# A change to a kernel

A Trainium2 kernel in raw Bass. Each change is traced through the code before it is run; then its result is given, and at the end why.

## The inputs

From the reference program:

~~~python
kernel_name = 'mk_hybrid_d2_jaxref_r4_2a8d07'
~~~

The reference program's inputs, by name, type and shape:

~~~text
L0_attn_a_x: float32 [2, 2048, 256]
L0_attn_a_W_in: float32 [256, 512]
L0_attn_a_W_xproj: float32 [256, 128]
L0_attn_a_W_dt: float32 [64, 256]
L0_attn_a_b_dt: float32 [256]
L0_attn_a_W_out: float32 [256, 256]
L0_attn_a_b_out: float32 [256]
L0_attn_a_W_res: float32 [256, 32]
L0_attn_a_A_log: float32 [16]
L0_attn_b_attn_W: float32 [256, 512]
L0_attn_b_attn_b: float32 [512]
L0_attn_b_freq_W: float32 [512, 64]
L0_attn_b_freq_b: float32 [64]
L0_attn_b_out_W: float32 [128, 256]
L0_attn_b_out_b: float32 [256]
L0_attn_b_proj_W: float32 [256, 256]
L0_attn_b_proj_b: float32 [256]
L0_attn_b_identity: float32 [256]
L0_ffn_slot_init: float32 [64, 256]
L0_ffn_w1: float32 [512, 128]
L0_ffn_b1: float32 [128]
L0_ffn_w2: float32 [128, 64]
L0_ffn_b2: float32 [64]
L0_ffn_tau: float32 [1]
L0_ffn_Wih: float32 [768, 256]
L0_ffn_Whh: float32 [768, 256]
L0_ffn_bih: float32 [768]
L0_ffn_bhh: float32 [768]
L0_ffn_wq: float32 [256, 64]
L0_ffn_bq: float32 [64]
L0_ffn_wk: float32 [256, 64]
L0_ffn_bk: float32 [64]
L0_ffn_wv: float32 [256, 256]
L0_ffn_bv: float32 [256]
L0_ffn_ln_g: float32 [256]
L0_ffn_ln_b: float32 [256]
L0_ffn_wvp: float32 [256, 256]
L0_ffn_bvp: float32 [256]
L0_ffn_wo: float32 [256, 256]
L0_ffn_bo: float32 [256]
L1_attn_a_W_in: float32 [1024, 256]
L1_attn_a_conv_w: float32 [512, 4]
L1_attn_a_conv_b: float32 [512]
L1_attn_a_k_ssm: float32 [512, 1024]
L1_attn_a_D_skip: float32 [512]
L1_attn_a_W_out: float32 [256, 512]
L1_attn_b_Wq: float32 [256, 256]
L1_attn_b_Wk: float32 [256, 256]
L1_attn_b_Wv: float32 [256, 256]
L1_attn_b_Wo: float32 [256, 256]
L1_ffn_W1: float32 [1024, 256]
L1_ffn_b1: float32 [1024]
L1_ffn_W2: float32 [256, 1024]
L1_ffn_b2: float32 [256]
~~~

## The kernel

This version passes the check below. Parts that the changes do not touch are left out, as marked.

~~~python
import numpy as np
from contextlib import ExitStack
import concourse.bass as bass
from concourse import mybir
F32 = mybir.dt.float32
I32 = mybir.dt.int32
ACT = mybir.ActivationFunctionType
ALU = mybir.AluOpType
AX = mybir.AxisListType
P = 128
B, T, D = 2, 2048, 256
NT = B * T // P
TB = T // P
# ... lines 14 to 27 left out
    def sb(self, name, shape, dt=F32):
        return self.stack.enter_context(self.nc.sbuf_tensor(f"{self.name}_{name}", shape, dt))
    def ps(self, name, shape):
        return self.stack.enter_context(self.nc.psum_tensor(f"{self.name}_{name}", shape, F32))
    def sem(self, name):
        self.sems.append(self.nc.alloc_semaphore(f"{self.name}_{name}"))
        return self.sems[-1]
# ... lines 35 to 59 left out
def layernorm_phase(nc, env, name, natural=None):
    G, U = 4, 8
    x, xnT = env["x"], env["xnT"]
    with Phase(nc, name) as ph:
# ... lines 64 to 81 left out
        with nc.Block() as block:
            @block.vector
            def _(dve):
# ... lines 85 to 91 left out
                with dve.Fori(0, turns) as i:
                    for s in range(2):
# ... lines 94 to 97 left out
                        if natural is not None:
                            dve.wait_ge(natural_done, i * 2 + s + 1)
                        for g in range(G):
                            nc.vector.tensor_scalar(xn[:, s, g, :], x[:, bass.ds((i * 2 + s) * G + g, 1), :],
                                                    mvs[:, s, g, 0:1], mvs[:, s, g, 1:2],
                                                    ALU.subtract, ALU.mult).then_inc(xn_done, 1)
            @block.scalar
            def _(act):
# ... lines 106 to 108 left out
                nc.scalar.activation(lnv[:, :], mv[:, :, 1], ACT.Ln, bias=env["ln_eps"][:, 0:1]).then_inc(ln_done, 1)
                act.wait_ge(ln_done, 1)
                nc.scalar.activation(rstd[:, :], lnv[:, :], ACT.Exp, scale=-0.5).then_inc(rstd_done, 1)
# ... lines 112 to 131 left out
            if natural is not None:
# ... lines 133 to 136 left out
                        for s in range(2):
                            pool.wait_ge(xn_done, (i * 2 + s) * G + G)
                            nc.gpsimd.tensor_copy(natural[:, bass.ds((i * 2 + s) * G, G), :], xn[:, s, :, :]).then_inc(natural_done, 1)
# ... lines 140 to 147 stand in the diff
H_START = 0.01
def scan_inputs_phase(nc, env):
    ins, xnT, table, gate = env["ins"], env["xnT"], env["table"], env["gate"]
    TURNS = TB
    DH = P
    TU = T // 4
    with Phase(nc, "prep") as ph:
        w_in = ph.sb("w_in", [P, KD, 2 * D])
        w_xp = ph.sb("w_xp", [P, KD, R + 4 * N])
        w_res = ph.sb("w_res", [P, KD, 2 * N])
        w_rep = ph.sb("w_rep", [P, KD, 6, N, E])
        w_dt = ph.sb("w_dt", [R, D])
        b_dt = ph.sb("b_dt", [1, D])
        zero = ph.sb("zero", [PAD, 2 * D])
# ... lines 162 to 164 left out
        rT = ph.sb("rT", [R, B, P])
# ... lines 166 to 170 left out
        dts = ph.sb("dts", [P, B, E, 2, J])
# ... lines 172 to 188 left out
        scratch = env["scratch"]
        with nc.Block() as block:
# ... lines 191 to 222 left out
            def _(pe):
# ... lines 224 to 226 left out
                with pe.Fori(0, TURNS) as i:
# ... lines 228 to 246 left out
                    for b in range(B):
                        for q in range(6):
                            dst = (p_t0[b * N * E:(b + 1) * N * E, q, :] if q < 4 else p_t1[b * N * E:(b + 1) * N * E, q - 4, :])
# ... lines 250 to 260 left out
            def _(act):
# ... lines 262 to 264 left out
                with act.Fori(0, TURNS // 2) as pair:
                    for s in range(2):
# ... lines 267 to 287 left out
                        nc.scalar.activation(big[:, :], e[:, :], ACT.Ln, bias=env["ones"][:, 0:1]).then_inc(log_done, 1)
                for u in range(T // TU):
                    act.wait_ge(unit_done, 4 * u + 4)
                    nc.scalar.activation(xrs[:, :], xsq[:, :], ACT.Ln, scale=2.0 ** 40).then_inc(root_done, 1)
                    act.wait_ge(root_done, 2 * u + 1)
                    nc.scalar.activation(xrs[:, :], xrs[:, :], ACT.Exp, scale=-0.5, bias=env["unit_bias"][:, 0:1]).then_inc(root_done, 1)
            @block.vector
            def _(dve):
                dve.sem_inc(dts_done, 2)
                with dve.Fori(0, TURNS // 2) as pair:
                    for s in range(2):
# ... lines 299 to 316 left out
                        nc.vector.scalar_tensor_tensor(
                            dts[:, :, :, 0, :].rearrange("p b e j -> p (b e) j"), p_dt[:, :].rearrange("p (f j) -> p f j", j=J), 0.0,
                            big[:, :].rearrange("p (f j) -> p f j", j=J), ALU.max, ALU.add).then_inc(poly_done, 1)
                        dve.wait_ge(poly_done, i * 8 + 8)
                        dve.wait_ge(silu_done, (i + 1) * 3 + 1)
                        nc.vector.tensor_tensor(
                            dts[:, :, :, 1, :].rearrange("p b e j -> p (b e) j"), dts[:, :, :, 0, :].rearrange("p b e j -> p (b e) j"),
                            xin[:, s, :, :].rearrange("p b (e j) -> p (b e) j", j=J), ALU.mult).then_inc(dts_done, 1)
                dve.wait_ge(tab_copied, 2 * TURNS + 2)
                for u in range(T // TU):
                    xr = [table[:, u * TU:(u + 1) * TU, 2 + c] for c in range(2)]
                    if u:
                        dve.wait_ge(soft_done, 2 * u)
                    nc.vector.tensor_scalar(xr0[:, :], xr[0], EPS_PHASE, None, ALU.add).then_inc(unit_done, 1)
                    nc.vector.tensor_tensor(xsq[:, :], xr[1], xr[1], ALU.mult).then_inc(unit_done, 1)
                    dve.wait_ge(unit_done, 4 * u + 2)
                    nc.vector.tensor_tensor(xrs[:, :], xr0[:, :], xr0[:, :], ALU.mult).then_inc(unit_done, 1)
                    dve.wait_ge(unit_done, 4 * u + 3)
                    nc.vector.tensor_tensor(xsq[:, :], xsq[:, :], xrs[:, :], ALU.add).then_inc(unit_done, 1)
# ... lines 336 to 384 stand in the diff
            engine.sem_inc(counts[1][who], FINAL[who] - (len(order) - order.index(first)))
# ... lines 386 to 391 stand in the diff
                sp.dma_start(y_mask[:, :], ins["c_y_mask"]).then_inc(const, 16)
                sp.dma_start(mean_mat[:, :], ins["c_mean"]).then_inc(const, 16)
                sp.dma_start(h_start[:, :], ins["c_h_start"]).then_inc(const, 16)
                a_src = ins["L0_attn_a_A_log"].unsqueeze(1).to_broadcast([N, E])
                for b in range(B):
                    sp.dma_start(a_log[b * N * E:(b + 1) * N * E, :], a_src).then_inc(const, 16)
# ... lines 398 to 498 stand in the diff
                pe.wait_ge(start, 3)
                def carrier(par, slot):
                    for q in range(4):
                        rows = slice(32 * q, 32 * q + 32)
                        last = nc.tensor.matmul(p_car[slot][rows, 0:2], mean_mat[rows, :], hs[rows, :], start=False, stop=True)
                    last.then_inc(counts[par]["pe"], 1)
                def epsilon(slot, start=True):
# ... lines 506 to 523 stand in the diff
                            epsilon(1 - slot)
# ... lines 525 to 531 stand in the diff
                epsilon(0, start=False)
            @block.scalar
            def _(act):
                nc.scalar.preload_act_table_set(EXP_LN)
                act.wait_ge(const, 16 * 5)
                act.wait_ge(start, 3)
                nc.scalar.activation(a_pos[:, :], a_log[:, :], ACT.Exp).then_inc(a_ready, 1)
# ... lines 539 to 697 stand in the diff
        w_out = ph.sb("w_out", [P, KD, D])
        b_out = ph.sb("b_out", [1, D])
        yt = ph.sb("yt", [P, 2, KD, P])
        p_o = [ph.ps(f"p_o{s}", [P, 512]) for s in range(2)]
        loaded, yt_done, o_done, added = ph.sem("loaded"), ph.sem("yt_done"), ph.sem("o_done"), ph.sem("added")
        with nc.Block() as block:
# ... lines 704 to 708 left out
            def _(act):
                with act.Fori(0, NT // 2) as i:
                    for s in range(2):
                        act.wait_ge(o_done, i * 2 + s + 1)
                        nc.scalar.activation(yt[:, s, :, :], gated[:, :, bass.ds((i * 2 + s) * P, P)], ACT.Copy).then_inc(yt_done, 1)
# ... lines 714 to 732 left out
def recurrence_layer(nc, env):
    layernorm_phase(nc, env, "ln_a")
    with Phase(nc, "rec") as ph:
        env["table"] = ph.sb("table", [P, T + PAD, 6])
        env["gate"] = ph.sb("gate", [P, 2, B, T])
# ... lines 738 to 740 left out
SLOTS, TOPK = 64, 8
DQ, DH = D // 4, D // 2
# ... lines 743 to 746 left out
        self.sem, self.names = sem, names.split()
    def after(self, engine, name):
        engine.wait_ge(self.sem, self.names.index(name) + 1)
# ... lines 750 to 760 left out
def route_phase(nc, env, name):
    ins, xnT, xn, alphaT = env["ins"], env["xnT"], env["xn"], env["alphaT"]
    G = 4
    with Phase(nc, name) as ph:
        w1 = ph.sb("w1", [P, 2 * KD, DH])
# ... lines 766 to 782 left out
        inv = ph.sb("inv", [P, 2, G])
        alpha = ph.sb("alpha", [P, 2, G, SLOTS])
# ... lines 785 to 796 left out
        taken = ph.sem("taken")
        chain = Chain(first, "abs_tau tau mean mean_copied bias bias1")
        turns_a, turns_b = NT // G // 2, TB // G // 2
        with nc.Block() as block:
# ... lines 801 to 821 left out
            def _(pe):
# ... lines 823 to 834 left out
                with pe.Fori(0, turns_a) as i:
# ... lines 836 to 842 left out
                    for s in range(2):
# ... lines 844 to 846 left out
                        for g in range(G):
                            dst = p_l[s][:, g * SLOTS:(g + 1) * SLOTS]
# ... lines 849 to 937 left out
def slot_phase(nc, env, name):
    ins, slots, sums, values = env["ins"], env["slots"], env["slot_sums"], env["slot_values"]
    W = {"wihT": ("c_WihT", 3 * D), "whhT": ("c_WhhT", 3 * D), "wq": ("L0_ffn_wq", DQ), "wk": ("L0_ffn_wk", DQ),
         "wv": ("L0_ffn_wv", D), "wvp": ("L0_ffn_wvp", D), "wo": ("L0_ffn_wo", D)}
    with Phase(nc, name) as ph:
# ... lines 943 to 948 left out
        denom, inv = ph.sb("denom", [P, 1]), ph.sb("inv", [P, 1])
        si, siT, sT = ph.sb("si", [P, D]), ph.sb("siT", [P, KD, P]), ph.sb("sT", [P, KD, P])
        rz, t1, t2, n_, s_new, snT = (ph.sb("rz", [P, 2 * D]), ph.sb("t1", [P, D]), ph.sb("t2", [P, D]), ph.sb("n", [P, D]),
# ... lines 952 to 961 left out
        DMAS = len(W) + 8 + KD
        with nc.Block() as block:
# ... lines 964 to 1022 left out
                def op(name, out, in_, func, **kw):
                    chain.before(act, name)
                    nc.scalar.activation(out, in_, func, **kw).then_inc(done, 1)
# ... lines 1026 to 1044 left out
            def _(dve):
                dve.wait_ge(loaded, 16 * DMAS)
                def op(name, build):
                    chain.before(dve, name)
                    build().then_inc(done, 1)
                def tt(name, out, a, b, alu):
                    op(name, lambda: nc.vector.tensor_tensor(out, a, b, alu))
# ... lines 1052 to 1129 left out
GT = 512
NG = B * T // GT
# ... lines 1132 to 1135 left out
def mix_start_phase(nc, env):
    ins, xnT, parts, mix, mix_bias = env["ins"], env["xnT"], env["parts"], env["mix"], env["mix_bias"]
    with Phase(nc, "mix0") as ph:
# ... lines 1139 to 1153 left out
        taken = ph.sem("taken")
        chain = Chain(first, "wide freq wT_p wT prod prod_copied lead bias_p bias_copied")
        DMAS = 4 + 3 * KD + 2 * KD + 2
# ... lines 1157 to 1234 left out
def mix_levels_phase(nc, env):
    ins, parts, mix, mix_bias, q_out = env["ins"], env["parts"], env["mix"], env["mix_bias"], env["q_out"]
    GP = GT // P
    W = D + 2 * NF
    with Phase(nc, "mix") as ph:
        sel = ph.sb("sel", [P, 2, P])
        g = ph.sb("g", [P, 2, GT])
        turns, off, red, arg, sc = (ph.sb(n, [P, 2, GT]) for n in ("turns", "off", "red", "arg", "sc"))
        zb = ph.sb("zb", [P, 2, GP, W])
        big, inv = ph.sb("big", [P, 2, GP]), ph.sb("inv", [P, 2, GP])
# ... lines 1245 to 1248 left out
        loaded, taken = ph.sem("loaded"), ph.sem("taken")
# ... lines 1250 to 1253 left out
        with nc.Block() as block:
# ... lines 1255 to 1259 left out
            def _(pe):
                def freqs(level, j, m):
                    slot, b = j % 2, j // (NG // B)
# ... lines 1263 to 1271 left out
                def products(j, m):
# ... lines 1273 to 1294 left out
            def _(act):
                def bias(j, m):
# ... lines 1297 to 1458 left out
def ternary_phase(nc, env, name):
    ins, x, xnT = env["ins"], env["x"], env["xnT"]
    GP = GT // P
    with Phase(nc, name) as ph:
# ... lines 1463 to 1466 left out
        sums, scale, minus = ph.sb("sums", [P, 2]), ph.sb("scale", [P, 2]), ph.sb("minus", [P, 2])
# ... lines 1468 to 1520 left out
                def op(name, build):
                    chain.before(dve, name)
                    build().then_inc(first, 1)
                op("scale", lambda: nc.vector.tensor_scalar(scale[:, :], p_h[0][:, 0:2], 0.5 / (D * DFF), 0.5 * EPS_TERNARY, ALU.mult, ALU.add))
# ... lines 1525 to 1541 left out
CT = CH // P
TAPS = 4
KT = 1024
NB = 256
BT = NB // P
BLOCKS = T // NB
KB = KT // NB
LAGS = KB + 1
RING = LAGS
DV = 320
def long_filter_phase(nc, env):
    ins, spectra, forward = env["ins"], env["filter_spectra"], env["forward"]
    with Phase(nc, "filter") as ph:
# ... lines 1555 to 1559 left out
        with nc.Block() as block:
# ... lines 1561 to 1587 left out
            def _(dve):
                dve.wait_ge(loaded, 64)
                nc.vector.tensor_tensor(taps[0:1, 0, :], taps[0:1, 0, :], skip[:, :], ALU.add).then_inc(skip_added, 1)
                for l in range(LAGS):
                    dve.wait_ge(k_copied, 4 * min(l + 1, KB))
                    for mt in range(2):
                        for c in range(2):
                            minus = (mt + c) % 2 == 0
                            dst, shifted = spectra[:, l, mt, c, :], k_spec[:, max(l - 1, 0), mt, 1 - c, :]
# ... lines 1597 to 1602 left out
def convolution_phase(nc, env):
    ins, x, xnT = env["ins"], env["x"], env["xnT"]
    G, forward, inverse = env["filter_spectra"], env["forward"], env["inverse"]
    STEPS = range(-1, BLOCKS + 2)
    HALO = TAPS - 1
    with Phase(nc, "conv") as ph:
# ... lines 1609 to 1617 left out
        gate = ph.sb("gate", [P, CT, NB])
# ... lines 1619 to 1627 left out
        taken = ph.sem("taken")
        DMAS = 3 + CT
# ... lines 1630 to 1815 left out
HEADS, HD = 16, 16
THETA = 10000.0
PARTS = 3
HG = 4
# ... lines 1820 to 1824 left out
def attention_inputs_phase(nc, env):
    ins, xnT, v, scratch = env["ins"], env["xnT"], env["v"], env["qk_scratch"]
    GP = GT // P
# ... lines 1828 to 1833 left out
        t1, t2, rot, rest = (ph.sb(n, [P, 2, GT]) for n in ("t1", "t2", "rot", "rest"))
# ... lines 1835 to 1840 left out
        last_done, xt_done, v_done, v_copied, taken = (ph.sem(n) for n in ("last_done", "xt_done", "v_done", "v_copied", "taken"))
# ... lines 1842 to 1919 left out
def attention_phase(nc, env):
    ins, v, out, scratch = env["ins"], env["v"], env["attended"], env["qk_scratch"]
    CHUNKS = T // GT
    GP = GT // P
    UNITS = HG * TB
    STEPS = [(c, kt) for c in range(CHUNKS) for kt in range(GP * (c + 1))]
# ... lines 1926 to 1936 left out
        mask_in = ph.sb("mask_in", [P, 2, P])
# ... lines 1938 to 1945 left out
        inv = ph.sb("inv", [P, GP, HG])
# ... lines 1947 to 1953 left out
        taken = ph.sem("taken")
# ... lines 1955 to 1961 left out
                def load(s, it):
                    b, hg = it // (GROUPS // B), it % (GROUPS // B)
                    for w, dst in enumerate((qT[s], kT[s])):
                        for n, term in enumerate(TERMS):
                            src = scratch[w, bass.ds(b, 1), term[w], bass.ds(hg * (HG * HD), HG * HD), :] if not isinstance(it, int) else \
                                scratch[w, b:b + 1, term[w], hg * HG * HD:(hg + 1) * HG * HD, :]
                            sp.dma_start(dst[n * HD:(n + 1) * HD, :, :], src.rearrange("o (h d) t -> d (o h) t", d=HD)).then_inc(qk_in[s], 16)
# ... lines 1969 to 2253 left out
    token, odd, half = np.arange(NB), np.arange(2), np.arange(NB // 2)
# ... lines 2255 to 2274 left out
def program(nc, env):
    with ExitStack() as stack:
# ... lines 2277 to 2279 left out
        env["scratch"] = nc.dram_tensor("scan_scratch", (B, T + PAD, 2 * D), F32, kind="Internal").ap()
        env["qk_scratch"] = nc.dram_tensor("qk_scratch", (2, B, PARTS, D, T), BF16, kind="Internal").ap()
# ... lines 2282 to 2294 left out
~~~

## The check

Each version is built for the chip and then run in the instruction-level simulator with its race detector on. The run must end, and the outputs must be finite and agree with the reference within bounds. A version can fail by a data race, a semaphore race, a deadlock, NaN or inf, wrong values, a read of memory that it has not written, or a refusal by the build. The simulator fills memory that was never written with NaN and refuses most reads of bytes that still belong to an earlier tile.

## Change 1, to the kernel above

~~~diff
--- before.py
+++ after.py
@@ -140,8 +140,8 @@
 N, R = 16, 64
 E = 4
 J = D // E
-C8 = 8
-PAD = 2 * C8
+CS = 32
+PAD = 2 * CS
 EPS_PHASE = 1e-10
 EPS_MAG = 1e-8
 LN2 = float(np.log(2.0))
@@ -336,49 +336,48 @@
                     dve.wait_ge(root_done, 2 * u + 2)
                     nc.vector.tensor_tensor(xr[0], xr0[:, :], xrs[:, :], ALU.mult).then_inc(soft_done, 1)
                     nc.vector.tensor_tensor(xr[1], xr[1], xrs[:, :], ALU.mult).then_inc(soft_done, 1)
-DVE_STEP = ["t", "c0", "t2", "w0", "r2", "w1", "sq0", "sq1", "n2", "uw0", "uw1", "h0", "h1", "hp", "nh", "A0", "lm", "dl", "dot", "el", "al", "arg", "pk"]
-ACT_STEP = ["l", "M", "E", "ln2", "L1", "rsq", "R", "th2", "l2", "inv", "lnh", "nsq", "ru", "lnn", "rs", "cm", "k2"]
-POOL_STEP = ["c1", "bx", "bxe", "A1", "PK", "u"]
+DVE_STEP = ["c", "w", "sq", "r2", "n2", "bx0", "bx1", "uw0", "uw1", "h0", "h1", "nh", "lm", "G", "dl", "dot", "s", "V0", "V1"]
+ACT_STEP = ["al", "l", "M", "ln2", "E", "L1", "rsq", "R", "th2", "l2", "inv", "lnh", "nsq", "lnn", "rs", "eG", "cm"]
 PE_STEP = ["carrier", "y"]
-STEPS = {"dve": (DVE_STEP, "h0"), "act": (ACT_STEP, "l2"), "pool": (POOL_STEP, "A1"), "pe": (PE_STEP, "carrier")}
+STEPS = {"dve": (DVE_STEP, "h0"), "act": (ACT_STEP, "l2"), "pe": (PE_STEP, "carrier")}
 def scan_phase(nc, env):
     ins, table, gate, gated = env["ins"], env["table"], env["gate"], env["xnT"]
     scratch = env["scratch"]
-    NCH = T // C8
+    NCH = T // CS
     SHIFT = 2.0 ** 10
-    FINAL = {who: C8 * len(order) for who, (order, _) in STEPS.items()}
+    HALF = float(np.log(0.5))
+    FINAL = {who: CS * len(order) for who, (order, _) in STEPS.items()}
+    CLEARS = len(STEPS)
+    LEAVERS = len(STEPS) + 1
     with Phase(nc, "scan") as ph:
-        step_in = ph.sb("step_in", [P, 2, C8, 2, J])
-        tab = ph.sb("tab", [P, 2, C8, 5])
-        tab_c = ph.sb("tab_c", [P, C8, 2])
-        c_masked = ph.sb("c_masked", [P, 2, C8, 2, 8])
+        step_in = ph.sb("step_in", [P, 2, CS, 2, J])
+        tab = ph.sb("tab", [P, 2, CS, 6])
+        c_masked = ph.sb("c_masked", [P, 2, CS, 2, 8])
         y_mask = ph.sb("y_mask", [P, 8])
         mean_mat = ph.sb("mean_mat", [P, 32])
         eps_row = ph.sb("eps_row", [1, 3])
         h_start = ph.sb("h_start", [P, 2])
         a_neg, a_log, a_pos = ph.sb("a_neg", [P, 1]), ph.sb("a_log", [P, 1]), ph.sb("a_pos", [P, 1])
-        alpha = ph.sb("alpha", [P, 2, C8, J])
-        decay = ph.sb("decay", [P, 2, C8, 2, J])
-        bx = ph.sb("bx", [P, 2, C8, 4, J])
-        hb = ph.sb("hb", [P, 2, 3, J])
-        pairs = {n: ph.sb(n, [P, 2, J]) for n in ("c", "w", "sq", "uw", "PK", "u", "pk")}
-        A = ph.sb("A", [P, 2, 2, J])
-        v = {n: ph.sb(n, [P, J]) for n in ("t", "t2", "r2", "n2", "nh", "lm", "dl", "el", "al", "arg", "k2",
-                                           "l", "M", "ln2", "E", "rsq", "L1", "R", "th2", "l2", "inv", "lnh", "ru", "cm")}
-        hs = ph.sb("hs", [P, 2])
-        squares, products = ph.sb("squares", [P, 3]), ph.sb("products", [P, 2])
-        dot, nsq, lnn, rs = (ph.sb(n, [P, 1]) for n in ("dot", "nsq", "lnn", "rs"))
+        alpha = ph.sb("alpha", [P, 2, J])
+        hb = ph.sb("hb", [P, 2, 2, J])
+        c, w, sq, uw, bx, V = (ph.sb(n, [P, 2, J]) for n in ("c", "w", "sq", "uw", "bx", "V"))
+        r2, n2, rsq, R, th2, l2, inv, lnh, nh, lm, G, dl, eG, cm = (
+            ph.sb(n, [P, J]) for n in ("r2", "n2", "rsq", "R", "th2", "l2", "inv", "lnh", "nh", "lm", "G", "dl", "eG", "cm"))
+        lr, M, E2, L1, ln2 = (ph.sb(n, [P, J]) for n in ("lr", "M", "E2", "L1", "ln2"))
+        hs, products = ph.sb("hs", [P, 2]), ph.sb("products", [P, 2])
+        squares, nsq, lnn = ph.sb("squares", [P, 3]), ph.sb("nsq", [P, 1]), ph.sb("lnn", [P, 1])
+        dot, s_, rs = (ph.sb(n, [P, 1]) for n in ("dot", "s", "rs"))
         p_car = [ph.ps(f"p_car{k}", [P, 512]) for k in range(2)]
         p_y = [ph.ps(f"p_y{k}", [P, 512]) for k in range(2)]
         const, start, a_ready, h_ready = ph.sem("const"), ph.sem("start"), ph.sem("a_ready"), ph.sem("h_ready")
         dma_in = [ph.sem(f"dma_in{k}") for k in range(2)]
-        tab_in, mask_in, alpha_in, decay_in = ph.sem("tab_in"), ph.sem("mask_in"), ph.sem("alpha_in"), ph.sem("decay_in")
+        tab_in, mask_in, bx_first, al_first = ph.sem("tab_in"), ph.sem("mask_in"), ph.sem("bx_first"), ph.sem("al_first")
         y_out, left, cleared, taken = ph.sem("y_out"), ph.sem("left"), ph.sem("cleared"), ph.sem("taken")
         counts = [{who: ph.sem(f"{who}_steps{par}") for who in STEPS} for par in range(2)]
         DMAS = B * E
         def after(engine, who, name, par, k):
             if k < 0:
-                par, k = 1 - par, C8 - 1
+                par, k = 1 - par, CS - 1
             engine.wait_ge(counts[par][who], k * len(STEPS[who][0]) + STEPS[who][0].index(name) + 1)
         def before_step_0(engine, who):
             order, first = STEPS[who]
@@ -386,6 +385,8 @@
         def leave(engine, k):
             if k == 1:
                 engine.sem_inc(left, 1)
+        def following(par, k):
+            return (par, k + 1) if k < CS - 1 else (1 - par, 0)
         with nc.Block() as block:
             @block.sync
             def _(sp):
@@ -398,101 +399,45 @@
                 def load(par, t0):
                     for b in range(B):
                         for e in range(E):
-                            src = scratch[b, bass.ds(t0, C8), e * 2 * J:(e + 1) * 2 * J].unsqueeze(0).to_broadcast([N, C8, 2 * J])
+                            src = scratch[b, bass.ds(t0, CS), e * 2 * J:(e + 1) * 2 * J].unsqueeze(0).to_broadcast([N, CS, 2 * J])
                             dst = step_in[b * N * E + e:(b + 1) * N * E:E, par, :, :, :].rearrange("p t f j -> p t (f j)")
                             sp.dma_start(dst, src).then_inc(dma_in[par], 16)
                 load(0, 0)
-                load(1, C8)
-                sp.sem_inc(cleared, len(STEPS))
+                sp.sem_inc(cleared, CLEARS)
                 with sp.Fori(0, NCH // 2) as i:
                     for par in range(2):
                         n = i * 2 + par
                         for who in STEPS:
                             sp.wait_ge(counts[1 - par][who], FINAL[who])
-                        sp.wait_ge(left, (n + 1) * len(STEPS))
+                        sp.wait_ge(left, (n + 1) * LEAVERS)
                         sp.sem_inc(taken, 1)
                         for who in STEPS:
                             sp.sem_clear(counts[1 - par][who]).then_inc(cleared, 1)
-                        sp.wait_ge(alpha_in, n + 1)
-                        load(par, (n + 2) * C8)
-                for par in range(2):
-                    sp.wait_ge(dma_in[par], (NCH // 2 + 1) * DMAS * 16)
+                        load(1 - par, (n + 1) * CS)
+                sp.wait_ge(dma_in[0], (NCH // 2 + 1) * DMAS * 16)
+                sp.wait_ge(dma_in[1], (NCH // 2) * DMAS * 16)
             @block.gpsimd
             def _(pool):
-                def tt(out, a, b, op):
-                    return nc.gpsimd.tensor_tensor(out, a, b, op)
                 for m, val in ((eps_row[:, 0:1], EPS_PHASE), (eps_row[:, 1:2], 0.0), (eps_row[:, 2:3], 1e-9)):
                     nc.gpsimd.memset(m[:, :], val).then_inc(start, 1)
                 pool.wait_ge(const, 16 * 5)
                 def tables(par, t0, n):
-                    nc.gpsimd.tensor_copy(tab[:, par, :, 0:2], table[:, bass.ds(t0, C8), 0:2]).then_inc(tab_in, 1)
-                    nc.gpsimd.tensor_copy(tab[:, par, :, 3:5], table[:, bass.ds(t0, C8), 2:4]).then_inc(tab_in, 1)
-                    nc.gpsimd.tensor_copy(tab_c[:, :, :], table[:, bass.ds(t0, C8), 4:6]).then_inc(tab_in, 1)
-                    pool.wait_ge(tab_in, n * 4 + 3)
+                    nc.gpsimd.tensor_copy(tab[:, par, :, :], table[:, bass.ds(t0, CS), :]).then_inc(tab_in, 1)
+                    pool.wait_ge(tab_in, n + 1)
                     pool.sem_inc(taken, 1)
-                    nc.gpsimd.tensor_scalar(tab[:, par, :, 2], tab[:, par, :, 0], -1.0, None, ALU.mult).then_inc(tab_in, 1)
-                    tt(c_masked[:, par, :, :, :].rearrange("p t c m -> p (t c) m"),
-                       tab_c[:, :, :].rearrange("p t c -> p (t c)").unsqueeze(2).to_broadcast([P, C8 * 2, 8]),
-                       y_mask[:, :].unsqueeze(1).to_broadcast([P, C8 * 2, 8]), ALU.mult).then_inc(mask_in, 1)
-                def b_product(par, k):
-                    return tt(bx[:, par, k, 1:4, :], step_in[:, par, k, 1, :].unsqueeze(1).to_broadcast([P, 3, J]),
-                              tab[:, par, k, 0:3].unsqueeze(2).to_broadcast([P, 3, J]), ALU.mult)
-                def b_shifted(par, k):
-                    return nc.gpsimd.tensor_scalar(bx[:, par, k, 0, :], bx[:, par, k, 1, :], EPS_PHASE, None, ALU.add)
-                def decays(par, n):
-                    pool.wait_ge(alpha_in, n + 1)
-                    pool.sem_inc(taken, 1)
-                    nc.gpsimd.tensor_scalar(decay[:, par, :, 0, :], alpha[:, par, :, :], -1.0, 1.0, ALU.mult, ALU.add).then_inc(decay_in, 1)
-                def expos(par):
-                    nc.gpsimd.tensor_scalar(decay[:, par, :, 1, :], alpha[:, par, :, :], -0.25, 1.25, ALU.mult, ALU.add).then_inc(decay_in, 1)
-                def after_state(par, k, slot, par_next, k_next):
-                    sem = counts[par]["pool"]
-                    state = hb[:, slot, 1:3, :]
-                    after(pool, "dve", "hp", par, k)
-                    tt(A[:, :, 1, :], state, bx[:, par_next, k_next, 2:4, :], ALU.mult).then_inc(sem, 1)
-                    after(pool, "dve", "A0", par, k)
-                    after(pool, "pool", "A1", par, k)
-                    tt(pairs["PK"][:, :, :], A[:, 0, :, :], A[:, 1, :, :], ALU.add).then_inc(sem, 1)
-                    after(pool, "act", "ru", par, k)
-                    tt(pairs["u"][:, :, :], state, v["ru"][:, :].unsqueeze(1).to_broadcast([P, 2, J]), ALU.mult).then_inc(sem, 1)
+                    nc.gpsimd.tensor_tensor(c_masked[:, par, :, :, :],
+                                            tab[:, par, :, 4:6].unsqueeze(3).to_broadcast([P, CS, 2, 8]),
+                                            y_mask[:, :].unsqueeze(1).unsqueeze(1).to_broadcast([P, CS, 2, 8]), ALU.mult).then_inc(mask_in, 1)
                 tables(0, 0, 0)
-                pool.wait_ge(tab_in, 4)
-                pool.wait_ge(dma_in[0], DMAS * 16)
-                for k in range(C8):
-                    b_product(0, k).then_inc(start, 1)
-                for k in range(C8):
-                    pool.wait_ge(start, 3 + C8)
-                    b_shifted(0, k).then_inc(start, 1)
-                decays(0, 0)
-                expos(0)
-                before_step_0(pool, "pool")
-                after_state(1, C8 - 1, 1, 0, 0)
                 with pool.Fori(0, NCH // 2) as i:
                     for par in range(2):
                         n = i * 2 + par
-                        sem = counts[par]["pool"]
-                        pool.wait_ge(cleared, (n + 1) * len(STEPS))
+                        pool.wait_ge(cleared, (n + 1) * CLEARS)
                         pool.sem_inc(taken, 1)
-                        for k in range(C8):
-                            slot, nxt = k % 2, 1 - par
-                            after(pool, "act", "cm", par, k - 1)
-                            after(pool, "pool", "u", par, k - 1)
-                            tt(pairs["c"][:, 1, :], pairs["u"][:, 1, :], v["cm"][:, :], ALU.mult).then_inc(sem, 1)
-                            if k == 0:
-                                after(pool, "pe", "y", par, -1)
-                                tables(nxt, (n + 1) * C8, n + 1)
-                                pool.wait_ge(dma_in[nxt], ((n + 1) // 2 + 1) * (DMAS * 16))
-                                pool.wait_ge(tab_in, n * 4 + 8)
-                                pool.sem_inc(taken, 1)
-                            b_product(nxt, k).then_inc(sem, 1)
-                            after(pool, "pool", "bx", par, k)
-                            b_shifted(nxt, k).then_inc(sem, 1)
-                            if k == 3:
-                                decays(nxt, n + 1)
-                            if k == 4:
-                                expos(nxt)
-                            after_state(par, k, slot, par if k < C8 - 1 else nxt, (k + 1) % C8)
-                            leave(pool, k)
+                        after(pool, "pe", "y", par, -1)
+                        after(pool, "dve", "V1", par, -1)
+                        pool.sem_inc(left, 1)
+                        tables(1 - par, (n + 1) * CS, n + 1)
             @block.tensor
             def _(pe):
                 pe.wait_ge(const, 16 * 5)
@@ -506,18 +451,18 @@
                     nc.tensor.matmul(p_car[slot][:, 0:3], env["ones"][0:1, :], eps_row[:, :], start=start, stop=not start)
                 epsilon(1)
                 before_step_0(pe, "pe")
-                after(pe, "dve", "h1", 1, C8 - 1)
+                after(pe, "dve", "h1", 1, CS - 1)
                 carrier(1, 1)
-                after(pe, "pe", "carrier", 1, C8 - 1)
+                after(pe, "pe", "carrier", 1, CS - 1)
                 pe.sem_inc(counts[1]["pe"], 1)
                 epsilon(0)
                 with pe.Fori(0, NCH // 2) as i:
                     for par in range(2):
                         n = i * 2 + par
-                        pe.wait_ge(cleared, (n + 1) * len(STEPS))
+                        pe.wait_ge(cleared, (n + 1) * CLEARS)
                         pe.wait_ge(mask_in, n + 1)
                         pe.sem_inc(taken, 1)
-                        for k in range(C8):
+                        for k in range(CS):
                             slot = k % 2
                             after(pe, "dve", "h1", par, k)
                             carrier(par, slot)
@@ -525,7 +470,7 @@
                             for half in range(2):
                                 for comp in range(2):
                                     last = nc.tensor.matmul(p_y[par][J * half:J * half + J, k * 4:k * 4 + 4],
-                                                            hb[:, slot, 2 * comp, :], c_masked[:, par, k, comp, 4 * half:4 * half + 4],
+                                                            hb[:, slot, comp, :], c_masked[:, par, k, comp, 4 * half:4 * half + 4],
                                                             start=(comp == 0), stop=(comp == 1))
                             last.then_inc(counts[par]["pe"], 1)
                             leave(pe, k)
@@ -539,159 +484,144 @@
                 act.wait_ge(a_ready, 1)
                 nc.scalar.activation(a_neg[:, :], a_pos[:, :], ACT.Copy, scale=-1.0).then_inc(a_ready, 1)
                 act.wait_ge(a_ready, 2)
-                def op(par, name, src, func, **kw):
-                    dst = {"lnn": lnn, "rs": rs}.get(name, v.get(name))
-                    nc.scalar.activation(dst[:, :], src[:, :], func, **kw).then_inc(counts[par]["act"], 1)
-                def alphas(par):
-                    nc.scalar.activation(alpha[:, par, :, :], step_in[:, par, :, 0, :], ACT.Exp, scale=a_neg[:, 0:1]).then_inc(alpha_in, 1)
+                def op(par, dst, src, func, **kw):
+                    nc.scalar.activation(dst, src, func, **kw).then_inc(counts[par]["act"], 1)
                 def after_state(par, k, slot):
                     after(act, "act", "th2", par, k)
-                    op(par, "l2", v["th2"], ACT.Ln, bias=EPS_MAG)
+                    op(par, l2[:, :], th2[:, :], ACT.Ln, bias=EPS_MAG)
                     after(act, "act", "l2", par, k)
-                    op(par, "inv", v["l2"], ACT.Exp, scale=-0.5)
+                    op(par, inv[:, :], l2[:, :], ACT.Exp, scale=-0.5)
                     after(act, "dve", "nh", par, k)
-                    op(par, "lnh", v["nh"], ACT.Ln)
+                    op(par, lnh[:, :], nh[:, :], ACT.Ln)
                     after(act, "pe", "carrier", par, k)
-                    nc.scalar.activation(squares[:, :], p_car[slot][:, 0:3], ACT.Square, accum_out=nsq[:, :]).then_inc(counts[par]["act"], 1)
-                    after(act, "act", "lnh", par, k)
-                    op(par, "ru", v["lnh"], ACT.Exp, scale=-0.5)
+                    op(par, squares[:, :], p_car[slot][:, 0:3], ACT.Square, accum_out=nsq[:, :])
                     after(act, "act", "nsq", par, k)
-                    op(par, "lnn", nsq, ACT.Ln)
+                    op(par, lnn[:, :], nsq[:, :], ACT.Ln)
                     after(act, "act", "lnn", par, k)
-                    op(par, "rs", lnn, ACT.Exp, scale=-0.5)
-                    after(act, "dve", "arg", par, k)
-                    op(par, "cm", v["arg"], ACT.Exp, scale=-0.5)
-                    after(act, "dve", "pk", par, k)
-                    nc.scalar.activation(v["k2"][:, :], pairs["pk"][:, 1, :], ACT.Square).then_inc(counts[par]["act"], 1)
+                    op(par, rs[:, :], lnn[:, :], ACT.Exp, scale=-0.5, bias=HALF)
+                    after(act, "dve", "G", par, k)
+                    op(par, eG[:, :], G[:, :], ACT.Exp, scale=0.5)
+                    after(act, "dve", "s", par, k)
+                    op(par, cm[:, :], dl[:, :], ACT.Exp, scale=s_[:, 0:1])
                 act.wait_ge(dma_in[0], DMAS * 16)
-                alphas(0)
+                nc.scalar.activation(alpha[:, 0, :], step_in[:, 0, 0, 0, :], ACT.Exp, scale=a_neg[:, 0:1]).then_inc(al_first, 1)
                 before_step_0(act, "act")
                 act.wait_ge(h_ready, 2)
-                after_state(1, C8 - 1, 1)
+                after_state(1, CS - 1, 1)
                 with act.Fori(0, NCH // 2) as i:
                     for par in range(2):
                         n = i * 2 + par
-                        act.wait_ge(cleared, (n + 1) * len(STEPS))
+                        act.wait_ge(cleared, (n + 1) * CLEARS)
                         act.sem_inc(taken, 1)
-                        for k in range(C8):
+                        for k in range(CS):
+                            nxt, k_nxt = following(par, k)
+                            if k == CS - 1:
+                                act.wait_ge(dma_in[nxt], ((n + 1) // 2 + 1) * (DMAS * 16))
+                            op(par, alpha[:, (k + 1) % 2, :], step_in[:, nxt, k_nxt, 0, :], ACT.Exp, scale=a_neg[:, 0:1])
                             after(act, "dve", "r2", par, k)
-                            op(par, "l", v["r2"], ACT.Ln)
+                            op(par, lr[:, :], r2[:, :], ACT.Ln, bias=EPS_MAG)
                             after(act, "act", "l", par, k)
-                            op(par, "M", v["l"], ACT.Exp, scale=0.5)
+                            op(par, M[:, :], lr[:, :], ACT.Exp, scale=0.5)
+                            after(act, "dve", "n2", par, k)
+                            op(par, ln2[:, :], n2[:, :], ACT.Ln, scale=SHIFT * SHIFT, bias=SHIFT * SHIFT * (EPS_PHASE * EPS_PHASE + 1e-24))
                             after(act, "act", "M", par, k)
-                            op(par, "E", v["M"], ACT.Exp, scale=-2.0)
-                            after(act, "dve", "n2", par, k)
-                            op(par, "ln2", v["n2"], ACT.Ln, scale=SHIFT * SHIFT)
+                            op(par, E2[:, :], M[:, :], ACT.Exp, scale=-2.0)
                             after(act, "act", "E", par, k)
-                            op(par, "L1", v["E"], ACT.Ln, bias=1.0)
+                            op(par, L1[:, :], E2[:, :], ACT.Ln, bias=1.0)
                             after(act, "act", "ln2", par, k)
-                            op(par, "rsq", v["ln2"], ACT.Exp, scale=-0.5, bias=float(np.log(2.0 * SHIFT)))
+                            op(par, rsq[:, :], ln2[:, :], ACT.Exp, scale=-0.5, bias=float(np.log(2.0 * SHIFT)))
                             after(act, "act", "L1", par, k)
-                            op(par, "R", v["L1"], ACT.Exp, scale=-1.0)
+                            op(par, R[:, :], L1[:, :], ACT.Exp, scale=-1.0)
                             after(act, "act", "R", par, k)
-                            op(par, "th2", v["R"], ACT.Square, scale=2.0, bias=-1.0)
+                            op(par, th2[:, :], R[:, :], ACT.Square, scale=2.0, bias=-1.0)
                             after_state(par, k, k % 2)
                             leave(act, k)
-                            if k == 1:
-                                act.wait_ge(dma_in[1 - par], ((n + 1) // 2 + 1) * (DMAS * 16))
-                                alphas(1 - par)
             @block.vector
             def _(dve):
                 dve.wait_ge(const, 16 * 5)
                 dve.wait_ge(start, 3)
                 def tt(sem, out, a, b, op):
                     nc.vector.tensor_tensor(out, a, b, op).then_inc(sem, 1)
-                def ts(sem, out, a, s1, s2, op0, op1=None):
-                    (nc.vector.tensor_scalar(out, a, s1, s2, op0, op1) if op1 is not None else nc.vector.tensor_scalar(out, a, s1, None, op0)).then_inc(sem, 1)
                 def stt(sem, out, in0, scalar, in1, op0, op1, **kw):
                     nc.vector.scalar_tensor_tensor(out, in0, scalar, in1, op0, op1, **kw).then_inc(sem, 1)
-                def both(m):
-                    return m.unsqueeze(1).to_broadcast([P, 2, J])
-                def after_state(par, k, slot, par_next, k_next, wait_tables=None):
+                def b_products(sem, par, k):
+                    for comp in range(2):
+                        nc.vector.tensor_scalar(bx[:, comp, :], step_in[:, par, k, 1, :], tab[:, par, k, comp:comp + 1], None, ALU.mult).then_inc(sem, 1)
+                def after_state(par, k, slot):
                     sem = counts[par]["dve"]
-                    state = hb[:, slot, 1:3, :]
+                    nxt, k_nxt = following(par, k)
                     after(dve, "dve", "h0", par, k)
-                    ts(sem, hb[:, slot, 1, :], hb[:, slot, 0, :], EPS_PHASE, None, ALU.add)
                     after(dve, "act", "th2", par, k)
-                    stt(sem, v["nh"][:, :], hb[:, slot, 0, :], 2 * EPS_PHASE, v["th2"][:, :], ALU.mult, ALU.add)
-                    if wait_tables is not None:
-                        after(dve, "pool", "bx", par, 0)
-                    after(dve, "dve", "hp", par, k)
-                    tt(sem, A[:, :, 0, :], state, bx[:, par_next, k_next, 1:3, :], ALU.mult)
+                    stt(sem, nh[:, :], hb[:, slot, 0, :], 2 * EPS_PHASE, th2[:, :], ALU.mult, ALU.add)
                     after(dve, "act", "inv", par, k)
-                    stt(sem, v["lm"][:, :], v["inv"][:, :], 2 * EPS_MAG, v["l2"][:, :], ALU.mult, ALU.add)
-                    if wait_tables is not None:
-                        dve.wait_ge(decay_in, wait_tables * 2 + 2)
+                    stt(sem, lm[:, :], inv[:, :], 2 * EPS_MAG, l2[:, :], ALU.mult, ALU.add)
+                    after(dve, "act", "lnh", par, k)
                     after(dve, "dve", "lm", par, k)
-                    tt(sem, v["dl"][:, :], decay[:, par_next, k_next, 0, :], v["lm"][:, :], ALU.mult)
+                    tt(sem, G[:, :], lm[:, :], lnh[:, :], ALU.subtract)
+                    stt(sem, dl[:, :], alpha[:, (k + 1) % 2, :], 1.0, lm[:, :], ALU.subtract, ALU.mult)
                     after(dve, "act", "nsq", par, k)
-                    if wait_tables is not None:
-                        dve.wait_ge(tab_in, wait_tables * 4 + 4)
-                    stt(sem, products[:, :], p_car[slot][:, 0:2], 1.0, tab[:, par_next, k_next, 3:5], ALU.mult, ALU.mult, accum_out=dot[:, :])
-                    tt(sem, v["el"][:, :], decay[:, par_next, k_next, 1, :], v["lm"][:, :], ALU.mult)
+                    stt(sem, products[:, :], p_car[slot][:, 0:2], 1.0, tab[:, nxt, k_nxt, 2:4], ALU.mult, ALU.mult, accum_out=dot[:, :])
+                    after(dve, "act", "rs", par, k)
                     after(dve, "dve", "dot", par, k)
-                    ts(sem, v["al"][:, :], v["dl"][:, :], dot[:, 0:1], None, ALU.mult)
-                    after(dve, "dve", "al", par, k)
-                    after(dve, "act", "rs", par, k)
-                    stt(sem, v["arg"][:, :], v["al"][:, :], rs[:, 0:1], v["el"][:, :], ALU.mult, ALU.subtract)
-                    after(dve, "pool", "PK", par, k)
-                    tt(sem, pairs["pk"][:, :, :], pairs["PK"][:, :, :], both(v["ru"][:, :]), ALU.mult)
+                    nc.vector.tensor_scalar(s_[:, :], rs[:, :], dot[:, 0:1], -0.125, ALU.mult, ALU.add).then_inc(sem, 1)
+                    after(dve, "act", "eG", par, k)
+                    stt(sem, V[:, 0, :], hb[:, slot, 0, :], EPS_PHASE, eG[:, :], ALU.add, ALU.mult)
+                    tt(sem, V[:, 1, :], hb[:, slot, 1, :], eG[:, :], ALU.mult)
+                def output(par, t0):
+                    nc.vector.tensor_tensor(
+                        gated[:, :, :].rearrange("p h (b t) -> p (h b) t", b=B)[:, :, bass.ds(t0, CS)],
+                        p_y[par][:, 0:4 * CS].rearrange("p (t m) -> p m t", m=4),
+                        gate[:, :, :, :].rearrange("p h b t -> p (h b) t")[:, :, bass.ds(t0, CS)], ALU.mult).then_inc(y_out, 1)
+                dve.wait_ge(dma_in[0], DMAS * 16)
+                dve.wait_ge(tab_in, 1)
+                b_products(bx_first, 0, 0)
+                dve.wait_ge(bx_first, 2)
                 before_step_0(dve, "dve")
                 sem = counts[1]["dve"]
                 nc.vector.tensor_scalar(hs[:, :], h_start[:, :], float(J), None, ALU.mult).then_inc(h_ready, 1)
                 nc.vector.tensor_copy(hb[:, 1, 0, :], h_start[:, 0:1].to_broadcast([P, J])).then_inc(sem, 1)
                 dve.wait_ge(h_ready, 1)
-                nc.vector.tensor_copy(hb[:, 1, 2, :], h_start[:, 1:2].to_broadcast([P, J])).then_inc(sem, 1)
-                nc.vector.memset(v["th2"][:, :], H_START ** 2).then_inc(h_ready, 1)
+                nc.vector.tensor_copy(hb[:, 1, 1, :], h_start[:, 1:2].to_broadcast([P, J])).then_inc(sem, 1)
+                nc.vector.memset(th2[:, :], H_START ** 2).then_inc(h_ready, 1)
                 dve.wait_ge(h_ready, 2)
-                dve.wait_ge(start, 3 + 2 * C8)
-                after_state(1, C8 - 1, 1, 0, 0, 0)
+                dve.wait_ge(al_first, 1)
+                after_state(1, CS - 1, 1)
                 with dve.Fori(0, NCH // 2) as i:
                     for par in range(2):
                         n = i * 2 + par
                         sem = counts[par]["dve"]
-                        dve.wait_ge(cleared, (n + 1) * len(STEPS))
+                        dve.wait_ge(cleared, (n + 1) * CLEARS)
                         dve.sem_inc(taken, 1)
-                        for k in range(C8):
+                        for k in range(CS):
                             slot = k % 2
+                            nxt, k_nxt = following(par, k)
                             after(dve, "act", "cm", par, k - 1)
-                            after(dve, "dve", "pk", par, k - 1)
-                            tt(sem, v["t"][:, :], v["cm"][:, :], pairs["pk"][:, 0, :], ALU.add)
-                            after(dve, "pool", "u", par, k - 1)
-                            tt(sem, pairs["c"][:, 0, :], pairs["u"][:, 0, :], v["cm"][:, :], ALU.mult)
-                            after(dve, "dve", "t", par, k)
-                            tt(sem, v["t2"][:, :], v["t"][:, :], v["t"][:, :], ALU.mult)
-                            if k == 0:
-                                dve.wait_ge(counts[1 - par]["pool"], FINAL["pool"])
-                            after(dve, "dve", "c0", par, k)
-                            tt(sem, pairs["w"][:, 0, :], pairs["c"][:, 0, :], bx[:, par, k, 0, :], ALU.add)
-                            after(dve, "dve", "t2", par, k)
-                            after(dve, "act", "k2", par, k - 1)
-                            stt(sem, v["r2"][:, :], v["t2"][:, :], EPS_MAG, v["k2"][:, :], ALU.add, ALU.add)
-                            after(dve, "pool", "c1", par, k)
-                            tt(sem, pairs["w"][:, 1, :], pairs["c"][:, 1, :], bx[:, par, k, 2, :], ALU.add)
-                            for q in range(2):
-                                after(dve, "dve", f"w{q}", par, k)
-                                tt(sem, pairs["sq"][:, q, :], pairs["w"][:, q, :], pairs["w"][:, q, :], ALU.mult)
-                            after(dve, "dve", "sq1", par, k)
-                            stt(sem, v["n2"][:, :], pairs["sq"][:, 0, :], 1e-24, pairs["sq"][:, 1, :], ALU.add, ALU.add)
+                            after(dve, "dve", "V1", par, k - 1)
+                            tt(sem, c[:, :, :], V[:, :, :], cm[:, :].unsqueeze(1).to_broadcast([P, 2, J]), ALU.mult)
+                            after(dve, "dve", "c", par, k)
+                            tt(sem, w[:, :, :], c[:, :, :], bx[:, :, :], ALU.add)
+                            after(dve, "dve", "w", par, k)
+                            tt(sem, sq[:, :, :], w[:, :, :], w[:, :, :], ALU.mult)
+                            after(dve, "dve", "sq", par, k)
+                            tt(sem, r2[:, :], sq[:, 0, :], sq[:, 1, :], ALU.add)
+                            after(dve, "dve", "r2", par, k)
+                            stt(sem, n2[:, :], w[:, 0, :], 2 * EPS_PHASE, r2[:, :], ALU.mult, ALU.add)
+                            if k == CS - 1:
+                                dve.wait_ge(dma_in[nxt], ((n + 1) // 2 + 1) * (DMAS * 16))
+                                dve.wait_ge(tab_in, n + 2)
+                                dve.sem_inc(taken, 1)
+                            b_products(sem, nxt, k_nxt)
                             after(dve, "act", "rsq", par, k)
-                            for q in range(2):
-                                tt(sem, pairs["uw"][:, q, :], pairs["w"][:, q, :], v["rsq"][:, :], ALU.mult)
-                            after(dve, "dve", "uw0", par, k)
+                            stt(sem, uw[:, 0, :], w[:, 0, :], EPS_PHASE, rsq[:, :], ALU.add, ALU.mult)
+                            tt(sem, uw[:, 1, :], w[:, 1, :], rsq[:, :], ALU.mult)
                             after(dve, "act", "R", par, k)
-                            stt(sem, hb[:, slot, 0, :], v["R"][:, :], 0.5, pairs["uw"][:, 0, :], ALU.subtract, ALU.mult, accum_out=hs[:, 0:1])
-                            after(dve, "dve", "uw1", par, k)
-                            stt(sem, hb[:, slot, 2, :], v["R"][:, :], 0.5, pairs["uw"][:, 1, :], ALU.subtract, ALU.mult, accum_out=hs[:, 1:2])
-                            last = k == C8 - 1
-                            after_state(par, k, slot, 1 - par if last else par, (k + 1) % C8, n + 1 if last else None)
-                            if last:
-                                after(dve, "pe", "y", par, k)
-                                nc.vector.tensor_tensor(
-                                    gated[:, :, :].rearrange("p h (b t) -> p (h b) t", b=B)[:, :, bass.ds(n * C8, C8)],
-                                    p_y[par][:, 0:4 * C8].rearrange("p (t m) -> p m t", m=4),
-                                    gate[:, :, :, :].rearrange("p h b t -> p (h b) t")[:, :, bass.ds(n * C8, C8)], ALU.mult).then_inc(y_out, 1)
+                            for comp in range(2):
+                                after(dve, "dve", f"uw{comp}", par, k)
+                                stt(sem, hb[:, slot, comp, :], R[:, :], 0.5, uw[:, comp, :], ALU.subtract, ALU.mult, accum_out=hs[:, comp:comp + 1])
+                            after_state(par, k, slot)
                             leave(dve, k)
+                        after(dve, "pe", "y", par, CS - 1)
+                        output(par, n * CS)
 def scan_output_phase(nc, env):
     ins, x, gated = env["ins"], env["x"], env["xnT"]
     with Phase(nc, "yout") as ph:
~~~

### Trace

1. The diff in order.
   - `C8 = 8` becomes `CS = 32`, so `PAD` goes from 16 to 64. This touches `zero` [64, 512], `table` [P, T+64, 6] and the DRAM `scratch` (B, 2112, 512).
   - Step lists: pool leaves `STEPS`; dve has 19 names, act 17, pe 2.
   - Constants: `CLEARS`=3, `LEAVERS`=4, NCH=64, FINAL = 608, 544, 64.
   - Buffers: `tab` has 6 columns, `hb` is [P,2,2,J], `alpha` [P,2,J]; `decay`, `A`, `PK`, `u`, `pk` are gone.
   - sync: one chunk is loaded per turn into `1 - par`.
   - pool: only `tables`. pe: `hb[:, slot, comp, :]`. act and dve: new step bodies.

2. Names against increments, per step. dve loop: c, w, sq, r2, n2 (5), `b_products` (2), uw0, uw1, h0, h1 (11), then nh, lm, G, dl, dot, s, V0, V1 (19). This matches `DVE_STEP`. act: alpha, l, M, ln2, E, L1, rsq, R, th2 (9), then l2, inv, lnh, nsq, lnn, rs, eG, cm (17). `ACT_STEP` has the same order. pe: two. The counts close.

3. Prologue. `before_step_0` adds FINAL minus (len − index). dve: h0 is index 9, so 608−10=598; h0 and h1 give 600 and eight more give 608. act: l2 is index 9, 544−8=536, then eight: 544. pe: 64−2, the carrier, then `sem_inc` 1: 64. `after(..., 1, 31)` for h0 waits 31·19+10=599, which the first hb copy meets. For th2, act waits 31·17+9=536, met by the `sem_inc`; the memset behind it is closed by `act.wait_ge(h_ready, 2)` and dve's own wait.

4. Can the sync turn proceed? Turn n waits on `counts[1-par]` at FINAL, and on `left` ≥ 4(n+1). dve, act and pe add to `left` at k==1 of chunk n; pool adds after V1 of step −1 and y. Do those users finish every wait on `counts[1-par]` by k==1? Step 0 waits on step −1 (cm, V1), and pe waits only on h1. The output at the end of chunk n waits on `counts[par]`, y at 64. At k==1 nothing returns to the old parity. pool's two waits precede its `left`, directly. In the engines with `before_step_0`, no wait on parity 1's prologue counts comes after k==1 of chunk 0.

5. Does each engine wait before using the cleared counters? `cleared` starts at 3; chunk n needs 3(n+1). Turn 0 clears `counts[1]` three times, giving 6, which lets chunk 1 start. pool's turn n=0 needs 3, then waits y at parity 1 =64: met by the prologue. At n=1 it waits on parity 0 FINAL, counts complete only when chunk 0 ends, and sync's turn 1 cannot clear them before pool's `left`. Ordered.

   Could turn n+1's `left` be met by mixed increments? Leaving n+1 needs `cleared` 3(n+2), which follows turn n's clears. The total at turn n is exactly 4(n+1).

6. Load slots. `load(1 - par, (n+1)*CS)` overwrites `step_in[1-par]`, last read by chunk n−1. dve reads step_in[par, k] in `b_products` at step k−1; for k=31 of chunk n−1 that is step 30, and `alpha` likewise. FINAL of chunk n−1 covers both. Step 31 of chunk n−1 reads slot par for chunk n. Good. For the DMA count at chunk n, n+1 into slot 1: (1//2+1)=1 group at n=0, and at n=1 slot 0 needs 2 groups: prologue plus turn 1. At n=63, slot 0 needs 33; loads into slot 0 are 1+32=33. The final waits of 33 and 32 match. n is a loop expression, but `i*2+par` was already divided this way in the removed code.

   Can load n+1 be issued before step 31 of chunk n needs it? It needs only chunk n−1's FINAL counts and `left`, which dve, act and pe raise at k==1 and pool after V1 of step −1 and y. No cycle.

7. The last load starts at t0=64·32=2048 and reaches 2080. Scratch has T+PAD=2112 rows. Who writes the padding? `zero` is [PAD, 2*D] and `PAD` is used by name; the writing lines are left out. 64 partitions is legal. `table`'s columns 2048..2079 are read by `tables` too; their fill is also left out. The table grows by 48·24=1152 bytes, while scan buffers alter: step_in is 2·32·2·64·4=32768 (J=64) against 8192. Table (2112·24=50688), gate 2·2·2048·4=32768, and gated, if [P,2,4096] F32, 32768. c_masked adds 4096, tab 1536, and removed: decay 8192, bx 16384, alpha 4096→512. Net scan growth is about +24576+3072+1216−8192−15872−3584, small. Space raises no evident refusal.

8. tab and c_masked. pool turn n writes slot 1−par after y and V1 of chunk n−1. pe read c_masked[1-par] in chunk n−1; y covers it. dve read tab[1-par] up to step 30's dot and `b_products`; V1 at 608 follows in dve order, but is completion of dot covered? s waited on dot, and V1 follows. The bx products were waited? c of step 31 waits `V1` at step 30, count 19·31, which requires all earlier increments. Closed by count.
   Step 31 of chunk n waits `tab_in` n+2: prologue 1, turn n makes n+2. pool's reads for c_masked: `tab_in, n + 1` with argument n+1 waits n+2. pe's `mask_in` n+1 is met. Multiplied operands are 4-D with broadcasts [P,32,2,8], matching the output slice [P,32,2,8]. Both Pool instructions keep each core's own partitions.

9. PSUM. p_y[par] at k·4..k·4+4 covers 128 columns of a 512-column bank. At `output`, dve reads bank p_y[par] after y of k=31; pe then writes p_y[1-par] in chunk n+1. pe returns to p_y[par] in chunk n+2, which needs h1 there, and so dve order. Does a completed output precede? The output increments only `y_out`, but dve's `h1` count at chunk n+2 is incremented after it on a FIFO engine, with many self-waits between. Is the matter shown to the race detector? dve engine order with cumulative waits: chunk n+1's c waits on step counts, act's cm and dve's V1, not on `y_out`. The instruction completes in order on the strict FIFO queue, and the old code had the same `y_out` shape, with the output before `leave`; here it falls after `leave(dve, 31)`, a no-op at k≠1. Neutral.

10. p_car. pe's `epsilon(1 - slot)` precedes the next step's carrier. Readers of p_car[1-slot] are act's nsq and dve's dot of step k−1. What covers dot before epsilon at step k writes? h1 of step k implies dve's count beyond step k−1's dot; nsq is implied through dve's waits on cm. Closed by `after(pe, "dve", "h1", par, k)`.

11. dve/act hazards on reused buffers. `bx` is written at step k after n2; is the reader w complete? sq waited on w. In `b_products`, fine. alpha[(k+1)%2] is written by act at the step's start; the reader dl of step k−2 used (k−1)%2, the same slot. Act's cm(k−1) waited on s(k−1), count past dl(k−2). Closed. dl reads alpha of step k: al is index 0 and act's inv wait (index 10) covers it.
    dl written at k; reader cm(k−1) was waited by c(k). eG written at k: reader V1(k−1) precedes G(k) count. lm is written over while G(k−1) and dl(k−1) read it: earlier counts. dl's read of lm: `lm` waited before G, one instruction earlier. G overwritten: reader eG(k−1), before cm. V: c(k) reader, V0(k) later after waits. s_ written after cm(k−1). lr overwritten at k: M(k−1) done, since E waited. cm's `dl`: s (index 16) covers dl (14).

12. th2 overwritten by act at k: dve's nh(k−1) reader, covered by the lnh wait. R overwritten: h1(k−1) read it; R(k) follows r2(k), past h1. rsq, ln2: act waits. uw0 reads w0 and rsq; waits `rsq`. hb[slot] at k overwrites step k−2: pe's y(k−2) reads it. Does anything wait y? h0(k) waits R(k), which follows act's cm(k−1), which waited nsq(k−1), which waited carrier(k−1); carrier(k−1) is counted after y(k−2) on the pe count, 2(k−1)+1. Closed. For k=0,1 across the clear: chunk n's k=1 waits carrier(0) of the new counter, and y(31) precedes in matmul program order; k=0 needs y(30) through carrier(31) at 63.
    hs overwritten at k: carrier(k−1) read, closed the same way. nsq overwritten: lnn waited.

13. Does the new arithmetic match? Shifted squared norm: (w0+ε)²+w1² = r2+2ε·w0+ε²; the `ln2` bias supplies ε²+1e-24, times SHIFT². rsq = 2·SHIFT·exp(−ln/2) = 2/|w|. R=1/(1+e^{−2M}), so (R−0.5)·2=tanh M. th2=(2R−1)². Old nh: hb0·2ε+th2, same. Old r2 = (cm+...)-based |c+bx|²+EPS_MAG; new adds EPS_MAG by the bias. G=lm−lnh, eG=exp(G/2)=|h|^.../|hp|.
    Old: arg = al·rs − el, with dl=(1−α)lm, al=dl·dot, el=(1.25−0.25α)lm, cm=exp(−arg/2), so exponent = lm/2 + (1−α)lm/8 − (1−α)lm·dot·rs/2. New: dl=(α−1)lm, s=rs·dot−0.125 with rs halved by `HALF`, exponent dl·s = −(1−α)lm·dot·rs_old/2 + (1−α)lm/8. eG supplies lm/2 and −lnh/2, the old `ru`. Equal. tab columns 2:4 are the soft pair formerly at 3:5; 4:6 is C.
    Old k2=cross term: replaced by sum of squares of w without epsilon. Equal within rounding.

14. Biases as floats: `bias=HALF`, `bias=EPS_MAG`, 1.0 and log(2·SHIFT). The old code already used EPS_MAG, 1.0 and log(2·SHIFT) as floats. HALF and SHIFT²·(1.000001e-20…≈1.0001e-20+1e-24)≈1.05e-14 are new values. Does a float bias need a registered constant? ScalarE takes immediates by the Trainium skill's activation page, and log(2·SHIFT) is already arbitrary. n2 may be slightly negative by rounding when w is near zero? At w0=−ε, r2+2εw0+ε² cancels, a set of measure near zero; w normally far larger.

15. DVE `wait` before dl's scalar use: s reads rs after its wait, dot after its wait. V0 reads hb. The prologue reads alpha[:,0]: (31+1)%2=0, behind `al_first`. tab[0] at 0: `tab_in` 1. bx_first waited 2. The scratch load of 32 rows per e gives 16×32 runs, well below descriptor limits.

16. Weighing. The riskiest new accesses are the reuse of hb against y(k−2), closed by the carrier wait, and the pool `tables` write, closed by `after(pool, "pe", "y", par, -1)` and `after(pool, "dve", "V1", par, -1)`. Residual doubt lies with unprinted padding writers and the float biases. The forecast is that the version passes.

Verdict before the run: it passes the check (chance of passing: 77 in 100).

### Result

The version passed the check. It also gave the right result on a Trainium2 chip.

## Why change 1 passed

A near version failed with a data race:

~~~text
PsumBankConflict: PSUM bank conflict (core 0): DVE READ(scan_p_car1) and the earlier Activation READ(scan_p_car1) both use PSUM bank 1, partitions 0-31, and nothing orders them: the earlier instruction is Activation instruction #209 and engine DVE is only synchronized with Activation instructions through #207.
Prior Instruction I-1886 : ACT Activation wait:S[scan_pe_steps1]>=63 out=[dt.float32@scan_squares_set:[[3, 128], [1, 3]], dt.float32@scan_nsq_set:[[1, 128], [1, 1]]] in=[dt.float32@scan_p_car1_set:[[512, 128], [1, 3]], 0, 1, 0] func=ActivationFunctionType.Square  update:S[scan_act_steps1]++1
[cut]
~~~

From that version to this one:

~~~diff
--- before.py
+++ after.py
@@ -337,5 +337,5 @@
                     nc.vector.tensor_tensor(xr[0], xr0[:, :], xrs[:, :], ALU.mult).then_inc(soft_done, 1)
                     nc.vector.tensor_tensor(xr[1], xr[1], xrs[:, :], ALU.mult).then_inc(soft_done, 1)
-DVE_STEP = ["c", "w", "sq", "r2", "n2", "bx0", "bx1", "uw0", "uw1", "h0", "h1", "nh", "lm", "dot", "G", "dl", "s", "V0", "V1"]
+DVE_STEP = ["c", "w", "sq", "r2", "n2", "bx0", "bx1", "uw0", "uw1", "h0", "h1", "nh", "lm", "G", "dl", "dot", "s", "V0", "V1"]
 ACT_STEP = ["al", "l", "M", "ln2", "E", "L1", "rsq", "R", "th2", "l2", "inv", "lnh", "nsq", "lnn", "rs", "eG", "cm"]
 PE_STEP = ["carrier", "y"]
@@ -346,5 +346,5 @@
     NCH = T // CS
     SHIFT = 2.0 ** 10
-    EIGHTH = float(np.log(0.125))
+    HALF = float(np.log(0.5))
     FINAL = {who: CS * len(order) for who, (order, _) in STEPS.items()}
     CLEARS = len(STEPS)
@@ -499,5 +499,5 @@
                     op(par, lnn[:, :], nsq[:, :], ACT.Ln)
                     after(act, "act", "lnn", par, k)
-                    op(par, rs[:, :], lnn[:, :], ACT.Exp, scale=-0.5, bias=EIGHTH)
+                    op(par, rs[:, :], lnn[:, :], ACT.Exp, scale=-0.5, bias=HALF)
                     after(act, "dve", "G", par, k)
                     op(par, eG[:, :], G[:, :], ACT.Exp, scale=0.5)
@@ -556,10 +556,10 @@
                     after(dve, "act", "inv", par, k)
                     stt(sem, lm[:, :], inv[:, :], 2 * EPS_MAG, l2[:, :], ALU.mult, ALU.add)
-                    after(dve, "pe", "carrier", par, k)
-                    stt(sem, products[:, :], p_car[slot][:, 0:2], 1.0, tab[:, nxt, k_nxt, 2:4], ALU.mult, ALU.mult, accum_out=dot[:, :])
                     after(dve, "act", "lnh", par, k)
                     after(dve, "dve", "lm", par, k)
                     tt(sem, G[:, :], lm[:, :], lnh[:, :], ALU.subtract)
                     stt(sem, dl[:, :], alpha[:, (k + 1) % 2, :], 1.0, lm[:, :], ALU.subtract, ALU.mult)
+                    after(dve, "act", "nsq", par, k)
+                    stt(sem, products[:, :], p_car[slot][:, 0:2], 1.0, tab[:, nxt, k_nxt, 2:4], ALU.mult, ALU.mult, accum_out=dot[:, :])
                     after(dve, "act", "rs", par, k)
                     after(dve, "dve", "dot", par, k)
~~~

The tightest place is `p_car[slot]`. ScalarE squares `p_car[slot][:, 0:3]` into `squares` and VectorE multiplies `p_car[slot][:, 0:2]` for `dot`, so two engines read one bank on the same partitions. The PSUM page of the Trainium skill states the rule, and the message applies it: two engines must not be in one bank × quadrant together, read against read included.

Here `after(dve, "act", "nsq", par, k)` stands before `dot`. It waits for 17k + 13 on act's count, 540 in the prologue at k = 31. The Square itself makes that increment on completion, so the reads cannot overlap.

The near version computed `dot` before `G`, behind `after(dve, "pe", "carrier", par, k)`. Square waits on the same matmul: `wait:S[scan_pe_steps1]>=63` is 31·2 + 1, and this instance is the prologue's. VectorE's newest ACT wait was then `inv`. With `l2`, `inv`, `lnh`, `nsq` in sequence, `inv` is #207 and Square #209, as the message says. Moving `dot` behind the `nsq` wait, with its place in `DVE_STEP` moved to match, orders the pair. The near version was not run on a chip; the skill page says such a collision is a hardware error there.

The trace in hindsight. Steps 10 to 12 carried the forecast by tracing buffer reuse through the counts. Step 10 checked the readers of `p_car` only against `epsilon`; no step set the Square against `dot` or cited `after(dve, "act", "nsq", par, k)`, the wait the near version lacked, and step 16 ranks other accesses as riskiest.

False numbers: step 7, "c_masked adds 4096, tab 1536", gives the new sizes; the growth is 3072 and 1216, as its own net sum uses. Step 14, "1.000001e-20", should be 1.0001e-20. Neither affects the forecast.

Step 7 rested on left-out lines for the padding fill, and step 14 on the activation page for the float biases; the pass, on simulator and chip, shows both worked for this input. Step 14's doubt about a negative `n2` did not show in these runs.

To carry over. When a change moves a PSUM read to another engine position or wait, list every engine that reads that bank × quadrant and check that one reader waits on the other's completion, not only on the matmul that both follow.
